# A change to a kernel

A Trainium2 kernel in raw Bass. Each change is traced through the code before it is run; then its result is given, and at the end why.

## The inputs

From the reference program:

~~~python
kernel_name = 'mk_dlrm_tower_d1_rec_r8_26dc84'
~~~

The reference program's inputs, by name, type and shape:

~~~text
dense_ctx: float32 [512, 16]
ids: int32 [512, 26]
tbl_0: float32 [125000, 32]
tbl_1: float32 [1250, 32]
tbl_2: float32 [12500, 32]
tbl_3: float32 [125000, 32]
tbl_4: float32 [125000, 32]
tbl_5: float32 [12500, 32]
tbl_6: float32 [12500, 32]
tbl_7: float32 [125000, 32]
tbl_8: float32 [12500, 32]
tbl_9: float32 [125000, 32]
tbl_10: float32 [12500, 32]
tbl_11: float32 [125000, 32]
tbl_12: float32 [125000, 32]
tbl_13: float32 [1250, 32]
tbl_14: float32 [1000, 32]
tbl_15: float32 [1250, 32]
tbl_16: float32 [12500, 32]
tbl_17: float32 [12500, 32]
tbl_18: float32 [1250, 32]
tbl_19: float32 [1250, 32]
tbl_20: float32 [1000, 32]
tbl_21: float32 [1000, 32]
tbl_22: float32 [1000, 32]
tbl_23: float32 [1250, 32]
tbl_24: float32 [1250, 32]
tbl_25: float32 [1250, 32]
W_top1: float32 [272, 512]
b_top1: float32 [512]
W_top2: float32 [512, 256]
b_top2: float32 [256]
W_top3: float32 [256, 1]
L0_rec_W1: float32 [128, 26, 26]
L0_rec_b1: float32 [128]
L0_rec_W2: float32 [128, 128, 26]
L0_rec_b2: float32 [128]
~~~

## The kernel

This version passes the check below. Parts that the changes do not touch are left out, as marked.

~~~python
import concourse.bass as bass
from concourse import mybir
from contextlib import ExitStack
B, F, K, H = 512, 26, 32, 128
P = 128
TILES = B // P
Q = P // K
CH = P // Q
NA, NB = 14, 12
HA, HB = NA // 2, NB // 2
ONE = F
NF = F + 1
WA, WB = 3, 2
SA, SB = WA + 1, WB + 1
QA, QB = HA * SA, HB * SB + HB // 2
IA, IB = 2 * QA, 2 * QB
PA = IA + HA * HA
PBO = IB + 1 + HB * HB
GUEST = PBO + IB + 1
B_ONE = 96
RB = B_ONE + NB
CROSS = PA + PBO
PAIRS = CROSS + NB * NA
PK = 64
XA, XB = HA + WA, HB + WB
EB = 2 * XA
EW = EB + 2 * XB
COL_ONE, COL_B = NA, NA + 1
GT = 3
GX = NB - GT
V1_COLS = ((0, PA), (PA, PBO + GT * NA), (CROSS + GT * NA, GX * NA))
D_IN, M1, M2 = 16, 512, 256
EG = 4
NE = CH // EG
PARTS = ((0, 4), (4, 12), (16, 16))
LOOKED = (20, 21)
NL, CUTS = len(LOOKED), 3
VP, VS = 125, 8
REST = B - P
BY_ACT = 2
BD_B = 2 * Q - BY_ACT
L1_TAKEN_AT = 1
BANK = 512
def pair_columns():
    half_a = [(x, (x + s - WA) % HA) for s in range(SA) for x in range(HA)]
    half_b = [(x, (x + s) % HB) for s in range(SB) for x in range(HB)] + [(x, x + SB) for x in range(HB // 2)]
    shifted = lambda pairs, f: [(x + f, y + f) for x, y in pairs]
    across = lambda f, n: [(f + x, f + n + y) for x in range(n) for y in range(n)]
    a = half_a + shifted(half_a, HA) + across(0, HA)
    b = shifted(half_b, NA) + shifted(half_b, NA + HB) + [(ONE, ONE)] + across(NA, HB)
    return a + b + [(a, NA + b) for b in range(NB) for a in range(NA)]
def build(nc, ids, tables, ids_looked, row_of, w1_xy, w1_yx, w2, b2, dense, wt1, bt1, wt2, bt2, wt3, ident_in, out):
    fp32, i32, fp16, bf16 = mybir.dt.float32, mybir.dt.int32, mybir.dt.float16, mybir.dt.bfloat16
    ALU, ACT = mybir.AluOpType, mybir.ActivationFunctionType
    ctx = ExitStack()
    with ctx:
        def sb(name, shape, dt=fp32):
            return ctx.enter_context(nc.sbuf_tensor(name, shape, dt))
        def sem(name):
            return ctx.enter_context(nc.semaphore(name))
# ... lines 61 to 65 left out
        TA = sb("TA", [PA, 1 + NB, P])
        TB = sb("TB", [GUEST, NA + 1, P])
        PTA = sb("PTA", [PK + IA, HA, P])
# ... lines 69 to 75 left out
        Fw = sb("Fw", [H, F, CROSS])
        Fa = sb("Fa", [H, 2 * XA, NB, 2 * XA])
# ... lines 78 to 85 left out
        ident = sb("identity", [P, P])
        lids = sb("looked_ids", [VP, NL, REST], i32)
        lids16 = sb("looked_ids_fp16", [VP, NL, REST], fp16)
        row_no = sb("row_no", [VP, VS])
        tab = sb("tab", [VP, NL, VS, K])
# ... lines 91 to 102 left out
        Y = sb("Y", [1, B])
        def in_place_of(tensor, start, shape):
            axes = "abcd"[:len(tensor.shape) - 1]
            flat = tensor[0:shape[0]].rearrange(f"p {' '.join(axes)} -> p ({' '.join(axes)})")
            return flat[:, start:start + shape[1] * shape[2]].rearrange("p (x y) -> p x y", y=shape[2])
        wA = in_place_of(Fa, 0, [PA, NB, H])
        wB = in_place_of(Fa, NB * H, [GUEST, NA, H])
        hd = in_place_of(w2s, 0, [P, M1 // P, B])
        h1 = in_place_of(Fb, 0, [P, M1 // P, P])
        h2 = in_place_of(Fb, M1, [P, M2 // P, P])
        Z = in_place_of(Fb, M1 + M2, [P, 2, P])
        scrap = sb("scrap", [1, 1])
        ps = [ctx.enter_context(nc.psum_tensor(f"ps{i}", [P, BANK], fp32)) for i in range(8)]
        psA, psB = ps[0:2], ps[2:4]
        psZ = ps[5], ps[4]
        psH1, psH2 = ps[6:8]
        psY = psH2[0:1, M2:M2 + P]
        psV = ps[3]
        psL = lambda t: (ps[7] if t < 3 else ps[5])[:, (t - 1) % 2 * NL * CUTS * K:((t - 1) % 2 + 1) * NL * CUTS * K]
        ids_in, pairs_in, ident_in_sb = sem("ids_in"), sem("pairs_in"), sem("identity_in")
        W2_CUTS = ((NA, NA + 4), (NA + 4, F), (0, NA // 2), (NA // 2, NA))
        w2_in = [sem(f"w2_part{n}_in") for n in range(len(W2_CUTS))]
        top_in = sem("top_in")
        lids_in, tab_in, lids_ready = sem("looked_ids_in"), sem("looked_tables_in"), sem("looked_ids_ready")
        part_cut, rest_left, hot_ready = sem("table_part_cut"), sem("table_rest_left"), sem("one_hot_ready")
        looked_done, looked_kept, looked_placed = sem("looked_up_in_psum"), sem("looked_up_in_sbuf"), sem("looked_up_placed")
        a_rows, b_rows = sem("a_rows_gathered"), [sem("b1_rows_gathered"), sem("b2_rows_gathered")]
        a_taken, b_taken = sem("a_rows_transposed"), [sem("b1_rows_transposed"), sem("b2_rows_transposed")]
        b2_in, b2_ready = sem("b2_in"), sem("b2_ready")
        cleared, ones_set, gap_set = sem("cleared"), sem("ones_set"), sem("gaps_set")
        w1_sum, w1_ready = sem("w1_summed"), sem("w1_ready")
        f_done = sem("f_in_psum")
        f_kept = [sem("f_in_sbuf_by_act"), sem("f_in_sbuf_by_dve")]
        tr_done = sem("transposed_in_psum")
        tr_kept = [sem("transposed_in_sbuf_by_act"), sem("transposed_in_sbuf_by_dve")]
        v_done, v_kept = sem("z1_weights_in_psum"), sem("z1_weights_in_sbuf")
        a_wrapped, b_wrapped = sem("a_fields_repeated"), sem("b_fields_repeated")
# ... lines 140 to 143 left out
        a_mom_done, b_mom_done = sem("a_moments_in_psum"), sem("b_moments_in_psum")
        a_mom_kept, b_mom_kept = sem("a_moments_in_sbuf"), sem("b_moments_in_sbuf")
        a1_a2_copies, fa_wrapped, fold_copies, fold_step = sem("a1_a2_copies"), sem("fa_j_repeated"), sem("fold_copies"), sem("fold_step")
        inner_folded, mixed_folded = sem("inner_weights_folded"), sem("mixed_weights_folded")
        gram_in, guests_in, w_guests_in = sem("gram_in"), sem("guests_in"), sem("guest_weights_in")
        z_done, z_kept = sem("z_in_psum"), sem("z_in_sbuf")
        h1_done, h1_kept = sem("h1_in_psum"), sem("h1_in_sbuf")
# ... lines 151 to 153 left out
        out_done = sem("out_written")
        by_dve = [n % 2 == 1 and n < 14 for n in range(F)]
        taken = lambda n: sum(d == by_dve[n] for d in by_dve[:n + 1])
        f_order = list(range(NA, F)) + list(range(NA))
        def in_banks(slots):
            return [slots[i:i + 4] for i in range(0, len(slots), 4)]
        early = in_banks([("PB", j) for j in range(NA, F)]) + in_banks([("PA", j) for j in range(NA)])
        late = in_banks([("A", j) for j in range(NA, F)]) + in_banks([("B", j) for j in range(NA)])
        banks = early + late
        weights_by_dve = [n >= len(early) and (n - len(early)) % 2 == 1 for n in range(len(banks))]
        weights_taken = lambda n: sum(d == weights_by_dve[n] for d in weights_by_dve[:n + 1])
        block = ctx.enter_context(nc.Block())
        def view(tensor, start, steps):
            base = tensor[:]
            return bass.AP(base.tensor, base.offset + start, [list(base.ap[0])] + ([[s, n] for s, n in steps if n > 1] or [[1, 1]]))
        def diagonal_a(copy, q):
            part = slice(q * K, (q + 1) * K)
            src = ex[part, :, 0:2 * XA].rearrange("p c (u f) -> p c u f", u=2)[:, :, :, WA:]
            return copy(bd[part, :, q, 0:NA].rearrange("p c (u f) -> p c u f", u=2), src)
        def diagonal_b(copy, q, u):
            part, e0, col = slice(q * K, (q + 1) * K), EB + u * XB, COL_B + u * HB
            return copy(bd[part, :, q, col:col + HB], ex[part, :, e0:e0 + HB])
        def take_f(copy, n):
            j, bank = f_order[n], ps[n % 8]
            copy(Fw[:, j, :], bank[:, 0:CROSS])
            if j < NA:
                mixed = bank[:, CROSS:PAIRS].rearrange("h (b u a) -> h b u a", b=NB, u=2)
                to = Fa[:, j // HA * XA + WA + j % HA].rearrange("h b (u a) -> h b u a", u=2)
                copy(to[:, :, :, 0:WA], mixed[:, :, :, HA - WA:])
                return copy(to[:, :, :, WA:], mixed)
            j -= NA
            mixed = bank[:, CROSS:PAIRS].rearrange("h (u b a) -> h u b a", u=2, a=NA)
            to = Fb[:, j // HB * XB + j % HB].rearrange("h (u b) a -> h u b a", u=2)
            copy(to[:, :, HB:, :], mixed[:, :, 0:WB, :])
            return copy(to[:, :, 0:HB, :], mixed)
        def take_moments(copy, kind, k):
            def put(dst, rows, start, n, col, row=0):
                src = (psA if kind == "A" else psB)[k % 2][row:row + rows, 0:EG * Q * NF]
                return copy(dst[start:start + rows].rearrange("p j (q c) -> p c q j", q=Q)[:, k * EG:(k + 1) * EG],
                            src.rearrange("p (c q j) -> p c q j", c=EG, q=Q)[:, :, :, col:col + n])
            if kind == "A":
                put(TA, PA, 0, 1 + NB, COL_ONE)
                put(PTA, IA, 0, HA, 0)
                return put(PTA, IA, PK, HA, HA)
            put(inner, IB + 1, 0, NB, COL_B)
            put(TB, PBO, 0, NA + 1, 0)
            return put(b_one, NB, 0, NA, 0, B_ONE)
        def take_weights(copy, n):
            src = ps[4 + n % 4][:].rearrange("p (s h) -> p s h", h=H)
            runs = []
            for s, (kind, j) in enumerate(banks[n]):
                if kind == "A":
                    place = (wA, 0, PA, j - NA)
                elif kind == "B":
                    place = (wB, 0, PBO, j)
                elif kind == "PA":
                    place = (wPA, j // HA * PK, IA, j % HA)
                else:
                    place = (w_inner, 0, IB + 1, j - NA)
                if runs and runs[-1][1][:3] == place[:3]:
                    runs[-1][2] += 1
                else:
                    runs.append([s, place, 1])
            for s, (dst, start, rows, at), count in runs:
                i = copy(dst[start:start + rows, at:at + count, :], src[0:rows, s:s + count, :])
            return i
        by_half = lambda t: t[:].rearrange("h (u j) b a -> h u j (b a)", u=2)
        @block.sync
        def _(sp):
            sp.dma_start(idx[:], ids.rearrange("(t p) f -> p t f", p=P)).then_inc(ids_in, 16)
            for n, (lo, hi) in enumerate(W2_CUTS):
                sp.dma_start(w2s[:, lo:hi, :], w2[:, lo:hi, :]).then_inc(w2_in[n], 16)
            sp.dma_start(t1[:, 0:2, :], wt1[0:2 * P, :].rearrange("(s p) n -> p s n", p=P)).then_inc(top_in, 16)
            sp.dma_start(t1[0:D_IN, 2, :], wt1[2 * P:2 * P + D_IN, :]).then_inc(top_in, 16)
            sp.dma_start(t2[:], wt2.rearrange("(s p) n -> p s n", p=P)).then_inc(top_in, 16)
            sp.dma_start(t3[:], wt3).then_inc(top_in, 16)
            sp.dma_start(c1[:], bt1).then_inc(top_in, 16)
            sp.dma_start(c2[:], bt2).then_inc(top_in, 16)
            sp.dma_start(den[:], dense).then_inc(top_in, 16)
            sp.wait_ge(tr_kept[0], len(early))
            sp.wait_ge(mixed_folded, 2)
            sp.dma_start(wB[PBO:GUEST, 0:NB, :], w_inner[:]).then_inc(w_guests_in, 16)
            with sp.Fori(NE, NE * TILES + 1, NE) as count:
                sp.wait_ge(b_mom_kept, count)
                sp.wait_ge(z_kept, count)
                sp.dma_start(TB[PBO:GUEST, 0:NB, :], inner[:]).then_inc(guests_in, 16)
                sp.dma_start(TB[PBO:PBO + GT * NA, NA, :], b_one[0:GT]).then_inc(gram_in, 16)
                sp.dma_start(gram[:], b_one[GT:NB]).then_inc(gram_in, 16)
            sp.wait_ge(y_kept, TILES)
            sp.dma_start(out, Y[:]).then_inc(out_done, 16)
            sp.wait_ge(out_done, 16)
        @block.gpsimd
        def _(pool):
            nc.gpsimd.memset(PTA[32:PK], 0.0).then_inc(gap_set, 1)
            pool.wait_ge(ids_in, 16)
            for t in range(TILES):
                for f in range(F):
                    if t > 0 and f in LOOKED:
                        continue
                    if t > 0 and f == 0:
                        pool.wait_ge(a_taken, t)
                    if t > 0 and f in (NA, max(LOOKED) + 1):
                        pool.wait_ge(b_taken[(f - NA) // HB], t)
                    nc.gpsimd.indirect_dma_start(
                        rows[:, f, :], None, tables[f],
                        bass.IndirectOffsetOnAxis(ap=idx[:, t, f:f + 1], axis=0),
                    ).then_inc(a_rows if f < NA else b_rows[(f - NA) // HB], 16)
        @block.vector
        def _(dve):
# ... lines 263 to 265 left out
            dve.wait_ge(w1_sum, 1)
            for c, step, n in ((WA * HA, QA, HA), (PA, QB, HB), (PA + IB, 1, 1)):
                for_both = [(step, 2), (1, n)] if n > 1 else [(1, 1)]
                nc.vector.tensor_copy(view(w1s, c, for_both), view(w1a, c, for_both)).then_inc(w1_ready, 1)
            nc.vector.memset(prod[:, :, PA + IB:PA + IB + 1], 1.0).then_inc(ones_set, 1)
            dve.wait_ge(cleared, 1)
            for q in range(Q):
                nc.vector.memset(bd[q * K:(q + 1) * K, :, q, COL_ONE:COL_ONE + 1], 1.0).then_inc(ones_set, 1)
            nc.vector.memset(wPA[32:PK], 0.0).then_inc(ones_set, 1)
            nc.vector.memset(prod[:, :, PA + PBO:PA + B_ONE], 0.0).then_inc(ones_set, 1)
            def one_hot(steps):
                for n in steps:
                    if n == 0:
                        dve.wait_ge(tab_in, 16 * (1 + NL))
                        dve.wait_ge(lids_ready, 1)
                    l, v = divmod(n, VS)
                    nc.vector.tensor_scalar(hot[:, l, v, :], lids16[:, l, :], row_no[:, v:v + 1], None,
                                            ALU.is_equal).then_inc(hot_ready, 1)
            def table_rest(n):
                dve.wait_ge(part_cut, n + 1)
                if n > 0:
                    dve.wait_ge(rest_left, n)
                nc.vector.tensor_tensor(rest[:], (rest if n else tab)[:], cuts[:, :, :, n, :],
                                        ALU.subtract).then_inc(rest_left, 1)
            hot_steps = {1: range(0, 4), 3: range(4, 10), 5: range(10, 12), 9: range(12, 14), 13: range(14, 16)}
            for n in range(F):
                if by_dve[n]:
                    one_hot(hot_steps.get(n, ()))
                    if n in (7, 11):
                        table_rest(n // 4 - 1)
                    dve.wait_ge(f_done, n + 1)
                    take_f(nc.vector.tensor_copy, n).then_inc(f_kept[1], 1)
            dve.wait_ge(b2_in, 16)
            nc.vector.tensor_scalar(b2k[:], b2s[:], float(K), None, ALU.mult).then_inc(b2_ready, 1)
            def circle(c0, chunks, col, e0, wrap, shifts, n):
                return nc.vector.tensor_tensor(
                    view(prod, c0 * (PA + RB) + col, [(PA + RB, chunks), (n, shifts), (1, n)]),
                    view(ex, c0 * EW + e0, [(EW, chunks), (0, shifts), (1, n)]),
                    view(ex, c0 * EW + e0 - wrap, [(EW, chunks), (1, shifts), (1, n)]), ALU.mult)
            def across(c0, chunks, col, e0, e1, n):
                return nc.vector.tensor_tensor(
                    view(prod, c0 * (PA + RB) + col, [(PA + RB, chunks), (n, n), (1, n)]),
                    view(ex, c0 * EW + e0, [(EW, chunks), (1, n), (0, n)]),
                    view(ex, c0 * EW + e1, [(EW, chunks), (0, n), (1, n)]), ALU.mult)
            def halves(lo, hi, width):
                first = 0 if width == XA else EB
                return ex[:, :, first:first + 2 * width].rearrange("p c (u f) -> p c u f", u=2)[:, :, :, lo:hi]
            def arrive_a(t):
                dve.wait_ge(a_rows, 16 * NA * t + 16 * NA)
                for u in range(2):
                    i = nc.vector.transpose(ex[:, :, u * XA + WA:(u + 1) * XA].rearrange("p c f -> p f c"),
                                            rows[:, u * HA:(u + 1) * HA, :])
                i.then_inc(a_taken, 1)
            def part_a(t, used):
                dve.wait_ge(a_taken, t + 1)
                nc.vector.tensor_copy(halves(0, WA, XA), halves(HA, XA, XA)).then_inc(a_wrapped, 1)
                if used is not None:
                    dve.wait_ge(b_mom_done, used)
                for q in range(Q):
                    diagonal_a(nc.vector.tensor_copy, q).then_inc(bd_a, 1)
                across(0, CH, IA, WA, XA + WA, HA)
                dve.wait_ge(a_wrapped, t + 1)
                for u in range(2):
                    i = circle(0, CH, u * QA, u * XA + WA, WA, SA, HA)
                i.then_inc(a_prods, 1)
            def arrive_b(u, t):
                e0 = EB + u * XB
                if u == 0:
                    dve.wait_ge(b_rows[0], 16 * HB * t + 16 * HB)
                else:
                    dve.wait_ge(b_rows[1], 16 * (HB - NL) * t + 16 * HB)
                nc.vector.transpose(ex[:, :, e0:e0 + HB].rearrange("p c f -> p f c"),
                                    rows[:, NA + u * HB:NA + (u + 1) * HB, :]).then_inc(b_taken[u], 1)
                dve.wait_ge(b_taken[u], t + 1)
                nc.vector.tensor_copy(ex[:, :, e0 + HB:e0 + XB], ex[:, :, e0:e0 + WB]).then_inc(b_wrapped, 1)
            def inside_b(u, c0, chunks):
                e0, col, c = EB + u * XB, PA + u * QB, slice(c0, c0 + chunks)
                one = PA + B_ONE + u * HB
                nc.vector.tensor_copy(prod[:, c, one:one + HB], ex[:, c, e0:e0 + HB])
                nc.vector.tensor_tensor(prod[:, c, col + SB * HB:col + QB], ex[:, c, e0:e0 + SB],
                                        ex[:, c, e0 + SB:e0 + HB], ALU.mult)
                return circle(c0, chunks, col, e0, 0, SB, HB)
            def place_looked(t):
                if isinstance(t, int) and t == 0:
                    return
                nc.vector.tensor_copy(rows[:, LOOKED[0]:LOOKED[0] + NL, :].rearrange("p f k -> p (f k)"),
                                      looked[:, bass.ds(t, 1), :, :].rearrange("p t f k -> p (t f k)")
                                      ).then_inc(looked_placed, 1)
                dve.wait_ge(looked_placed, t)
            def part_b(t):
# ... lines 356 to 372 left out
                dve.wait_ge(b1_prods, t + 1)
                dve.wait_ge(b_prods, len(PARTS) * t + len(PARTS))
            def first_layer(t):
                dve.wait_ge(h1_done, t + 1)
                nc.vector.tensor_tensor(h1[:], psH1[:].rearrange("p (m n) -> p m n", n=P),
                                        hd[:, :, bass.ds(t * P, P)], ALU.add).then_inc(h1_sum, 1)
                dve.wait_ge(h1_sum, t + 1)
                nc.vector.tensor_scalar(h1[:], h1[:], 0.0, None, ALU.max).then_inc(h1_kept, 1)
            def add(to, steps, source, start, source_steps):
                dst = view(Fw, to, steps)
                return nc.vector.tensor_tensor(dst, dst, view(source, start, source_steps), ALU.add)
            def fold_a(base, n_j, source, start, sj, sx, sy, second):
                full = SA - second
                at, shift = (WA * sx, sy) if not second else (WA * sy, sx)
                return add(base, [(CROSS, n_j), (HA, full), (1, HA)],
                           source, start + at, [(sj, n_j), (shift, full), (sx + sy, HA)])
            def fold_b(base, n_j, source, start, sj, sx, sy, second):
                shift = sy if second else sx
                add(base + second * HB, [(CROSS, n_j), (HB, SB - second), (1, HB)],
                    source, start + second * shift, [(sj, n_j), (shift, SB - second), (sx + sy, HB)])
                return add(base + SB * HB, [(CROSS, n_j), (1, HB // 2)],
                           source, start + SB * shift, [(sj, n_j), (sx + sy, HB // 2)])
            AJ, BJ = NB * 2 * XA, 2 * XB * NA
            def fold_inside_b(second):
                fold_b((NA + HB) * CROSS + PA, HB, Fb1, 0, 1, XB * HB, HB, second)
                return fold_b(NA * CROSS + PA + QB, HB, Fb2, 0, XB, HB * XB, 1, second)
            def fold_inside_a(second):
                fold_a(HA * CROSS, HA, Fa1, 0, 1, XA * HA, HA, second)
                return fold_a(QA, HA, Fa2, 0, XA, HA * XA, 1, second)
            def fold_mixed_a(second, half_pairs):
                if half_pairs:
                    for u in range(2):
                        i = fold_a(NA * CROSS + u * QA, NB, Fa, u * XA * (AJ + 1), 2 * XA, AJ, 1, second)
                    return i
                first, other = ((1, HA), (AJ, HA)) if second else ((AJ, HA), (1, HA))
                return add(NA * CROSS + IA, [(CROSS, NB), (HA, HA), (1, HA)], Fa,
                           (XA + WA) * AJ + WA if second else WA * AJ + XA + WA, [(2 * XA, NB), first, other])
            def fold_mixed_b(second, half_pairs):
                if half_pairs:
                    for u in range(2):
                        i = fold_b(PA + u * QB, NA, Fb, u * XB * (BJ + NA), 1, BJ, NA, second)
                    return i
                first, other = ((NA, HB), (BJ, HB)) if second else ((BJ, HB), (NA, HB))
                return add(PA + IB + 1, [(CROSS, NA), (HB, HB), (1, HB)], Fb,
                           XB * BJ if second else XB * NA, [(1, NA), first, other])
            dve.wait_ge(f_kept[0], sum(not d for d in by_dve[:NB]))
            dve.wait_ge(f_kept[1], sum(by_dve[:NB]))
            nc.vector.tensor_copy(by_half(Fb)[:, :, HB:XB], by_half(Fb)[:, :, 0:WB])
            b_across = Fw[:, NA:F, PA + IB + 1:CROSS]
            for u, to in enumerate((Fb1, Fb2)):
                src = b_across[:, u * HB:(u + 1) * HB].rearrange("h j (x y) -> h j x y", y=HB)
                nc.vector.tensor_copy(to[:, 0:HB, 0:HB, 0:HB], src)
                if u == 0:
                    nc.vector.tensor_copy(to[:, 0:HB, HB:XB, :], src[:, :, 0:WB, :])
                else:
                    nc.vector.tensor_copy(to[:, 0:HB, :, HB:XB], src[:, :, :, 0:WB])
                i = nc.vector.tensor_copy(to[:, HB:XB, 0:HB, 0:HB], src[:, 0:WB])
            i.then_inc(fold_copies, 1)
            dve.wait_ge(fold_copies, 1)
# ... lines 432 to 441 left out
            def take_b_moments(k, count):
                dve.wait_ge(b_mom_done, count)
                take_moments(nc.vector.tensor_copy, "B", k).then_inc(b_mom_kept, 1)
            dve.wait_ge(f_kept[0], F - sum(by_dve))
            dve.wait_ge(f_kept[1], sum(by_dve))
            fold_mixed_a(0, True)
            fold_mixed_a(0, False).then_inc(fold_step, 1)
            for k in range(NE):
                take_b_moments(k, k + 1)
                if k == NE - 1:
                    for t in range(1, TILES):
                        dve.wait_ge(looked_done, t)
                        nc.vector.tensor_reduce(looked[:, t, :, :],
                                                psL(t).rearrange("p (l s k) -> p l k s", l=NL, s=CUTS),
                                                mybir.AxisListType.X, ALU.add).then_inc(looked_kept, 1)
                    dve.wait_ge(looked_kept, TILES - 1)
                if k == 0:
                    fold_mixed_b(0, True)
                if k == 1:
                    fold_mixed_b(0, False).then_inc(fold_step, 1)
                if k == 2:
                    dve.wait_ge(fa_wrapped, 1)
                    dve.wait_ge(fold_step, 3)
                    fold_mixed_a(1, True)
                if k == 3:
                    fold_mixed_a(1, False).then_inc(mixed_folded, 1)
                if k == 4:
                    dve.wait_ge(fold_step, 4)
                    fold_mixed_b(1, True)
                if k == 5:
                    fold_mixed_b(1, False).then_inc(mixed_folded, 1)
            arrive_a(1)
            for n in range(len(banks)):
                if weights_by_dve[n]:
                    dve.wait_ge(tr_done, n + 1)
                    take_weights(nc.vector.tensor_copy, n).then_inc(tr_kept[1], 1)
            part_a(1, NE)
            part_b(1)
            for k in range(NE):
                take_b_moments(k, NE + k + 1)
                if k == L1_TAKEN_AT:
                    first_layer(0)
            with dve.Fori(2, TILES) as t:
                arrive_a(t)
                part_a(t, NE * t)
                part_b(t)
                for k in range(NE):
                    take_b_moments(k, NE * t + (k + 1))
                    if k == L1_TAKEN_AT:
                        first_layer(t - 1)
            for m in range(M1 // P):
                dve.wait_ge(h1_done, TILES + m)
                nc.vector.tensor_tensor(h1[:, m, :], ps[m][:, 0:P], hd[:, m, B - P:B], ALU.add).then_inc(h1_sum, 1)
        @block.scalar
        def _(act):
            act.dma_start(w1a[:], w1_xy).then_inc(pairs_in, 16)
            act.dma_start(w1b[:], w1_yx).then_inc(pairs_in, 16)
            act.dma_start(ident[:], ident_in).then_inc(ident_in_sb, 16)
            act.dma_start(lids[:], ids_looked[:, P:B].partition_broadcast(VP)).then_inc(lids_in, 16)
            act.dma_start(row_no[:], row_of).then_inc(tab_in, 16)
            act.dma_start(b2s[:], b2).then_inc(b2_in, 16)
            for l, f in enumerate(LOOKED):
                act.dma_start(tab[:, l], tables[f].rearrange("(p v) k -> p v k", p=VP)).then_inc(tab_in, 16)
            act.wait_ge(lids_in, 16)
            nc.scalar.copy(lids16[:], lids[:]).then_inc(lids_ready, 1)
            def table_part(n):
                if n == 0:
                    act.wait_ge(tab_in, 16 * (1 + NL))
                else:
                    act.wait_ge(rest_left, n)
                nc.scalar.copy(cuts[:, :, :, n, :], (rest if n else tab)[:]).then_inc(part_cut, 1)
            for n in range(F):
                if not by_dve[n]:
                    act.wait_ge(f_done, n + 1)
                    take_f(nc.scalar.copy, n).then_inc(f_kept[0], 1)
                if n in (4, 8, 12):
                    table_part(n // 4 - 1)
            act.wait_ge(f_kept[1], sum(by_dve))
            act.wait_ge(f_kept[0], F - sum(by_dve))
            for u, to in enumerate((Fa1, Fa2)):
                src = Fw[:, u * HA:(u + 1) * HA, IA:PA].rearrange("h j (x y) -> h j x y", y=HA)
                main = to[:, :, WA:, :] if u == 0 else to[:, :, :, WA:]
                nc.scalar.copy(main[:, WA:], src)
                if u == 0:
                    nc.scalar.copy(to[:, WA:, 0:WA, :], src[:, :, HA - WA:, :])
                else:
                    nc.scalar.copy(to[:, WA:, :, 0:WA], src[:, :, :, HA - WA:])
                i = nc.scalar.copy(main[:, 0:WA], src[:, HA - WA:])
            i.then_inc(a1_a2_copies, 1)
            act.wait_ge(v_done, 1)
            for s, (_, n) in enumerate(V1_COLS):
                i = nc.scalar.copy(v1[0:n, s, :], psV[0:n, s * H:(s + 1) * H])
            i.then_inc(v_kept, 1)
            act.wait_ge(top_in, 7 * 16)
            for m in range(M1 // P):
                act.wait_ge(hd_done, m + 1)
                nc.scalar.activation(hd[:, m, :], ps[4 + m][:], ACT.Identity, bias=c1[:, m:m + 1]).then_inc(hd_kept, 1)
                if m == M1 // P - 2:
                    nc.scalar.copy(by_half(Fa)[:, :, 0:WA], by_half(Fa)[:, :, HA:XA]).then_inc(fa_wrapped, 1)
            def take_a_moments(k, count):
                act.wait_ge(a_mom_done, count)
                take_moments(nc.scalar.copy, "A", k).then_inc(a_mom_kept, 1)
            def take_z(s, count):
                act.wait_ge(z_done, count)
                nc.scalar.activation(Z[:, s, :], psZ[s][:, 0:P], ACT.Identity,
                                     bias=b2k[:] if s else 0.0).then_inc(z_kept, NE // 2)
            def take_h2(t):
                act.wait_ge(h2_done, t + 1)
                for m in range(M2 // P):
                    i = nc.scalar.activation(h2[:, m, :], psH2[:, m * P:(m + 1) * P], ACT.Relu, bias=c2[:, m:m + 1])
                i.then_inc(h2_kept, 1)
            def take_y(t):
                act.wait_ge(y_done, t + 1)
                nc.scalar.copy(Y[:, bass.ds(t * P, P)], psY).then_inc(y_kept, 1)
            def take_weights_of(group):
                for n in group:
                    if not weights_by_dve[n]:
                        act.wait_ge(tr_done, n + 1)
                        take_weights(nc.scalar.copy, n).then_inc(tr_kept[0], 1)
            act.wait_ge(ones_set, 1 + Q + 2)
            take_weights_of(range(len(early)))
            act.wait_ge(gap_set, 1)
            act.wait_ge(cleared, 1)
            act.wait_ge(v_kept, 1)
            nc.scalar.copy(scrap[:], v1[0:1, 0, 0:1]).then_inc(z_kept, NE)
            def diagonal_b2(t):
                act.wait_ge(b_taken[1], t + 1)
                for q in range(BY_ACT):
                    diagonal_b(nc.scalar.copy, q, 1).then_inc(bd_act, 1)
            diagonal_b2(0)
            for k in range(NE):
                take_a_moments(k, k + 1)
            take_weights_of(range(len(early), len(banks)))
            act.wait_ge(b2_ready, 1)
            take_z(1, 1)
            diagonal_b2(1)
            take_z(0, 2)
            with act.Fori(0, TILES - 2) as t:
                for k in range(NE):
                    take_a_moments(k, NE * t + (NE + k + 1))
                take_h2(t)
                take_z(1, 2 * t + 3)
                take_y(t)
                diagonal_b2(t + 2)
                take_z(0, 2 * t + 4)
            for k in range(NE):
                take_a_moments(k, NE * (TILES - 1) + k + 1)
            take_h2(TILES - 2)
# ... lines 590 to 595 left out
            for m in range(M2 // P):
                act.wait_ge(h2_done, TILES + m)
                nc.scalar.activation(h2[:, m, :], ps[6 + m][:, 0:P], ACT.Relu, bias=c2[:, m:m + 1]).then_inc(h2_kept, 1)
            act.wait_ge(y_done, TILES)
            nc.scalar.copy(Y[:, B - P:B], psZ[1][0:1, 0:P]).then_inc(y_kept, 1)
        @block.tensor
        def _(pe):
            pe.wait_ge(w1_ready, 3)
            for n, j in enumerate(f_order):
# ... lines 605 to 609 left out
                nc.tensor.matmul(ps[n % 8][:, 0:PAIRS], w2s[:, j, :], w1s[:],
                                 start=True, stop=True).then_inc(f_done, 1)
            pe.wait_ge(ident_in_sb, 16)
            n = F - 8 + 1
# ... lines 614 to 617 left out
            pe.wait_ge(top_in, 7 * 16)
            for m in range(M1 // P):
                pe.wait_ge(f_kept[by_dve[F - 6 + m]], taken(F - 6 + m))
                nc.tensor.matmul(ps[4 + m][:], t1[0:D_IN, 2, m * P:(m + 1) * P], den[:],
                                 start=True, stop=True).then_inc(hd_done, 1)
            def moments(k, tile, reuse):
                if k == 0:
                    pe.wait_ge(bd_a, Q * tile + Q)
                    pe.wait_ge(bd_b, BD_B * tile + BD_B)
                    pe.wait_ge(bd_act, BY_ACT * tile + BY_ACT)
                    pe.wait_ge(a_prods, tile + 1)
                    pe.wait_ge(b1_prods, tile + 1)
                for n, (c0, _) in enumerate(PARTS):
                    if k * EG == c0:
                        pe.wait_ge(b_prods, len(PARTS) * tile + (n + 1))
                for bank, col, n, done, kept in ((psA[k % 2], 0, PA, a_mom_done, a_mom_kept),
                                                 (psB[k % 2], PA, RB, b_mom_done, b_mom_kept)):
                    if reuse is not None:
                        pe.wait_ge(kept, reuse)
                    for e in range(EG):
                        c = k * EG + e
                        i = nc.tensor.matmul(bank[0:n, e * Q * NF:(e + 1) * Q * NF], prod[:, c, col:col + n],
                                             bd[:, c, :, :], start=True, stop=True)
                    i.then_inc(done, 1)
            def z2_layer(t):
                pe.wait_ge(a_mom_kept, NE * t + NE)
                pe.wait_ge(b_mom_kept, NE * t + NE)
                pe.wait_ge(z_kept, NE * t + NE)
                terms = ([(wA[:, j, :], TA[:, 1 + j, :]) for j in range(NB)] +
                         [(wPA[:, j, :], PTA[:, j, :]) for j in range(HA)] +
                         [(wB[0:PBO, j, :], TB[0:PBO, j, :]) for j in range(NB, NA)] +
                         [(wB[:, j, :], TB[:, j, :]) for j in range(NB)])
                for n, (w, x) in enumerate(terms):
                    if n == len(terms) - NB:
                        pe.wait_ge(guests_in, 16 * t + 16)
                    i = nc.tensor.matmul(psZ[1][:, 0:P], w, x, start=(n == 0), stop=(n == len(terms) - 1))
                i.then_inc(z_done, 1)
            def z1_layer(t):
                nc.tensor.matmul(psZ[0][:, 0:P], v1[0:PA, 0, :], TA[:, 0, :], start=True, stop=False)
                pe.wait_ge(gram_in, 32 * t + 32)
                n = V1_COLS[1][1]
                nc.tensor.matmul(psZ[0][:, 0:P], v1[0:n, 1, :], TB[0:n, NA, :], start=False, stop=False)
                i = nc.tensor.matmul(psZ[0][:, 0:P], v1[0:GX * NA, 2, :], gram[:], start=False, stop=True)
                i.then_inc(z_done, 1)
            def layer1(t):
                for s, kept in ((1, NE + NE // 2), (0, 2 * NE)):
                    pe.wait_ge(z_kept, NE * t + kept)
                    for m in range(M1 // P):
                        i = nc.tensor.matmul(psH1[:, m * P:(m + 1) * P], t1[:, s, m * P:(m + 1) * P], Z[:, s, :],
                                             start=(s == 1 and m == 0), stop=(s == 0 and m == M1 // P - 1))
                i.then_inc(h1_done, 1)
            def layer2(t):
                pe.wait_ge(h1_kept, t + 1)
                for m in range(M2 // P):
                    for s in range(M1 // P):
                        i = nc.tensor.matmul(psH2[:, m * P:(m + 1) * P], t2[:, s, m * P:(m + 1) * P], h1[:, s, :],
                                             start=(s == 0), stop=(s == M1 // P - 1))
                i.then_inc(h2_done, 1)
            def layer3(t):
                pe.wait_ge(h2_kept, t + 1)
                for s in range(M2 // P):
                    i = nc.tensor.matmul(psY, t3[:, s:s + 1], h2[:, s, :], start=(s == 0), stop=(s == M2 // P - 1))
                i.then_inc(y_done, 1)
            def transpose_weights(group):
                for n in group:
                    if n < 4:
                        pe.wait_ge(hd_kept, n + 1)
                    else:
                        pe.wait_ge(tr_kept[weights_by_dve[n - 4]], weights_taken(n - 4))
                    for s, (kind, j) in enumerate(banks[n]):
                        c, m = {"A": (0, PA), "B": (PA, PBO), "PA": (0, IA), "PB": (PA, IB + 1)}[kind]
                        i = nc.tensor.transpose(ps[4 + n % 4][0:m, s * H:(s + 1) * H], Fw[:, j, c:c + m], ident[:])
                    i.then_inc(tr_done, 1)
            in_b = len(in_banks(range(NB)))
            pe.wait_ge(inner_folded, 1)
            transpose_weights(range(in_b))
            pe.wait_ge(inner_folded, 2)
            transpose_weights(range(in_b, len(early)))
            pe.wait_ge(hot_ready, NL * VS)
            pe.wait_ge(part_cut, CUTS)
            pe.wait_ge(tr_kept[0], weights_taken(5))
            for t in range(1, TILES):
                for l in range(NL):
                    o = psL(t)[:, l * CUTS * K:(l + 1) * CUTS * K]
                    for v in range(VS):
                        i = nc.tensor.matmul(o, hot[:, l, v, (t - 1) * P:t * P],
                                             cuts[:, l, v].rearrange("p s k -> p (s k)"), start=(v == 0), stop=(v == VS - 1))
                i.then_inc(looked_done, 1)
            pe.wait_ge(v_kept, 1)
            pe.wait_ge(ones_set, 1 + Q + 2)
            for k in range(NE):
                moments(k, 0, k - 1 if k >= 2 else None)
            pe.wait_ge(looked_kept, TILES - 1)
            for count, kind in ((1, "A"), (2, "B")):
                pe.wait_ge(mixed_folded, count)
                transpose_weights([n for n, slots in enumerate(banks) if slots[0][0] == kind])
            for kept, by in ((tr_kept[0], False), (tr_kept[1], True)):
                pe.wait_ge(kept, sum(d == by for d in weights_by_dve))
            pe.wait_ge(w_guests_in, 16)
            z2_layer(0)
            z1_layer(0)
            with pe.Fori(0, TILES - 1) as t:
                layer1(t)
                for k in range(NE):
                    moments(k, t + 1, NE * t + (NE + max(0, k - 1)))
                layer2(t)
                z2_layer(t + 1)
                layer3(t)
                z1_layer(t + 1)
            last = NE * (TILES - 1)
            for s, kept in ((1, last + NE + NE // 2), (0, last + 2 * NE)):
                pe.wait_ge(z_kept, kept)
                for m in range(M1 // P):
                    i = nc.tensor.matmul(ps[m][:, 0:P], t1[:, s, m * P:(m + 1) * P], Z[:, s, :],
                                         start=(s == 1), stop=(s == 0))
                    if s == 0:
                        i.then_inc(h1_done, 1)
            for s in range(M1 // P):
                pe.wait_ge(h1_kept_act, s + 1)
                for m in range(M2 // P):
                    i = nc.tensor.matmul(ps[6 + m][:, 0:P], t2[:, s, m * P:(m + 1) * P], h1[:, s, :],
                                         start=(s == 0), stop=(s == M1 // P - 1))
                    if s == M1 // P - 1:
                        i.then_inc(h2_done, 1)
            for s in range(M2 // P):
# ... lines 743 to 745 left out
def kernel(**inputs):
# ... lines 747 to 774 left out
    ap = {n: nc.dram_tensor(n, v.shape, mybir.dt.from_np(v.dtype), kind="ExternalInput").ap() for n, v in arrays.items()}
    out = nc.dram_tensor("y", (1, B), mybir.dt.float32, kind="ExternalOutput").ap()
# ... lines 777 to 781 left out
~~~

## The check

Each version is built for the chip and then run in the instruction-level simulator with its race detector on. The run must end, and the outputs must be finite and agree with the reference within bounds. A version can fail by a data race, a semaphore race, a deadlock, NaN or inf, wrong values, a read of memory that it has not written, or a refusal by the build. The simulator fills memory that was never written with NaN and refuses most reads of bytes that still belong to an earlier tile. The race detector takes semaphore waits and drains, with what follows from them, as order. Queue order serves between TensorE's matmuls and transposes, except in the row-tile case below; on another engine it does not order a compute instruction's write after an earlier compute instruction's read, whatever the distance. It also counts as data races, when nothing orders them, two engines on one PSUM bank and 32-partition quadrant, reads included; two matmuls from different row tiles of one tiling mode into one bank and quadrant; and two Pool instructions in which different Q7 cores both read or both write the same 16 partitions, the cores being counted from each operand's start partition. A wait on an engine's compute instruction covers its earlier compute instructions. Most reads of SBUF or PSUM bytes last written under another tensor's name are refused, padding included.

## Change 1, to the kernel above

~~~diff
--- before.py
+++ after.py
@@ -123,7 +123,7 @@
         W2_CUTS = ((NA, NA + 4), (NA + 4, F), (0, NA // 2), (NA // 2, NA))
         w2_in = [sem(f"w2_part{n}_in") for n in range(len(W2_CUTS))]
         top_in = sem("top_in")
-        lids_in, tab_in, lids_ready = sem("looked_ids_in"), sem("looked_tables_in"), sem("looked_ids_ready")
+        lids_in, row_no_in, tab_in, lids_ready = sem("looked_ids_in"), sem("row_numbers_in"), sem("looked_tables_in"), sem("looked_ids_ready")
         part_cut, rest_left, hot_ready = sem("table_part_cut"), sem("table_rest_left"), sem("one_hot_ready")
         looked_done, looked_kept, looked_placed = sem("looked_up_in_psum"), sem("looked_up_in_sbuf"), sem("looked_up_placed")
         a_rows, b_rows = sem("a_rows_gathered"), [sem("b1_rows_gathered"), sem("b2_rows_gathered")]
@@ -223,6 +223,11 @@
             sp.dma_start(idx[:], ids.rearrange("(t p) f -> p t f", p=P)).then_inc(ids_in, 16)
             for n, (lo, hi) in enumerate(W2_CUTS):
                 sp.dma_start(w2s[:, lo:hi, :], w2[:, lo:hi, :]).then_inc(w2_in[n], 16)
+                if n == 0:
+                    sp.dma_start(lids[:], ids_looked[:, P:B].partition_broadcast(VP)).then_inc(lids_in, 16)
+                    sp.dma_start(row_no[:], row_of).then_inc(row_no_in, 16)
+            for l, f in enumerate(LOOKED):
+                sp.dma_start(tab[:, l], tables[f].rearrange("(p v) k -> p v k", p=VP)).then_inc(tab_in, 16)
             sp.dma_start(t1[:, 0:2, :], wt1[0:2 * P, :].rearrange("(s p) n -> p s n", p=P)).then_inc(top_in, 16)
             sp.dma_start(t1[0:D_IN, 2, :], wt1[2 * P:2 * P + D_IN, :]).then_inc(top_in, 16)
             sp.dma_start(t2[:], wt2.rearrange("(s p) n -> p s n", p=P)).then_inc(top_in, 16)
@@ -276,7 +281,7 @@
             def one_hot(steps):
                 for n in steps:
                     if n == 0:
-                        dve.wait_ge(tab_in, 16 * (1 + NL))
+                        dve.wait_ge(row_no_in, 16)
                         dve.wait_ge(lids_ready, 1)
                     l, v = divmod(n, VS)
                     nc.vector.tensor_scalar(hot[:, l, v, :], lids16[:, l, :], row_no[:, v:v + 1], None,
@@ -287,11 +292,11 @@
                     dve.wait_ge(rest_left, n)
                 nc.vector.tensor_tensor(rest[:], (rest if n else tab)[:], cuts[:, :, :, n, :],
                                         ALU.subtract).then_inc(rest_left, 1)
-            hot_steps = {1: range(0, 4), 3: range(4, 10), 5: range(10, 12), 9: range(12, 14), 13: range(14, 16)}
+            hot_steps = {3: range(0, 6), 5: range(6, 10), 7: range(10, 13), 11: range(13, 16)}
             for n in range(F):
                 if by_dve[n]:
                     one_hot(hot_steps.get(n, ()))
-                    if n in (7, 11):
+                    if n in (9, 13):
                         table_rest(n // 4 - 1)
                     dve.wait_ge(f_done, n + 1)
                     take_f(nc.vector.tensor_copy, n).then_inc(f_kept[1], 1)
@@ -448,7 +453,7 @@
             fold_mixed_a(0, False).then_inc(fold_step, 1)
             for k in range(NE):
                 take_b_moments(k, k + 1)
-                if k == NE - 1:
+                if k == NE - 2:
                     for t in range(1, TILES):
                         dve.wait_ge(looked_done, t)
                         nc.vector.tensor_reduce(looked[:, t, :, :],
@@ -497,16 +502,10 @@
             act.dma_start(w1a[:], w1_xy).then_inc(pairs_in, 16)
             act.dma_start(w1b[:], w1_yx).then_inc(pairs_in, 16)
             act.dma_start(ident[:], ident_in).then_inc(ident_in_sb, 16)
-            act.dma_start(lids[:], ids_looked[:, P:B].partition_broadcast(VP)).then_inc(lids_in, 16)
-            act.dma_start(row_no[:], row_of).then_inc(tab_in, 16)
             act.dma_start(b2s[:], b2).then_inc(b2_in, 16)
-            for l, f in enumerate(LOOKED):
-                act.dma_start(tab[:, l], tables[f].rearrange("(p v) k -> p v k", p=VP)).then_inc(tab_in, 16)
-            act.wait_ge(lids_in, 16)
-            nc.scalar.copy(lids16[:], lids[:]).then_inc(lids_ready, 1)
             def table_part(n):
                 if n == 0:
-                    act.wait_ge(tab_in, 16 * (1 + NL))
+                    act.wait_ge(tab_in, 16 * NL)
                 else:
                     act.wait_ge(rest_left, n)
                 nc.scalar.copy(cuts[:, :, :, n, :], (rest if n else tab)[:]).then_inc(part_cut, 1)
@@ -514,7 +513,10 @@
                 if not by_dve[n]:
                     act.wait_ge(f_done, n + 1)
                     take_f(nc.scalar.copy, n).then_inc(f_kept[0], 1)
-                if n in (4, 8, 12):
+                if n == 0:
+                    act.wait_ge(lids_in, 16)
+                    nc.scalar.copy(lids16[:], lids[:]).then_inc(lids_ready, 1)
+                if n in (6, 10, 14):
                     table_part(n // 4 - 1)
             act.wait_ge(f_kept[1], sum(by_dve))
             act.wait_ge(f_kept[0], F - sum(by_dve))
@@ -536,8 +538,6 @@
             for m in range(M1 // P):
                 act.wait_ge(hd_done, m + 1)
                 nc.scalar.activation(hd[:, m, :], ps[4 + m][:], ACT.Identity, bias=c1[:, m:m + 1]).then_inc(hd_kept, 1)
-                if m == M1 // P - 2:
-                    nc.scalar.copy(by_half(Fa)[:, :, 0:WA], by_half(Fa)[:, :, HA:XA]).then_inc(fa_wrapped, 1)
             def take_a_moments(k, count):
                 act.wait_ge(a_mom_done, count)
                 take_moments(nc.scalar.copy, "A", k).then_inc(a_mom_kept, 1)
@@ -560,6 +560,7 @@
                         take_weights(nc.scalar.copy, n).then_inc(tr_kept[0], 1)
             act.wait_ge(ones_set, 1 + Q + 2)
             take_weights_of(range(len(early)))
+            nc.scalar.copy(by_half(Fa)[:, :, 0:WA], by_half(Fa)[:, :, HA:XA]).then_inc(fa_wrapped, 1)
             act.wait_ge(gap_set, 1)
             act.wait_ge(cleared, 1)
             act.wait_ge(v_kept, 1)
@@ -639,7 +640,13 @@
                         i = nc.tensor.matmul(bank[0:n, e * Q * NF:(e + 1) * Q * NF], prod[:, c, col:col + n],
                                              bd[:, c, :, :], start=True, stop=True)
                     i.then_inc(done, 1)
-            def z2_layer(t):
+            def weights_kept(kinds):
+                n = max(n for n, slots in enumerate(banks) if slots[0][0] in kinds)
+                for by in (False, True):
+                    pe.wait_ge(tr_kept[by], sum(d == by for d in weights_by_dve[:n + 1]))
+            def z2_layer(t, first=False):
+                if first:
+                    weights_kept(("A",))
                 pe.wait_ge(a_mom_kept, NE * t + NE)
                 pe.wait_ge(b_mom_kept, NE * t + NE)
                 pe.wait_ge(z_kept, NE * t + NE)
@@ -648,7 +655,11 @@
                          [(wB[0:PBO, j, :], TB[0:PBO, j, :]) for j in range(NB, NA)] +
                          [(wB[:, j, :], TB[:, j, :]) for j in range(NB)])
                 for n, (w, x) in enumerate(terms):
+                    if first and n == NB + HA:
+                        weights_kept(("B",))
                     if n == len(terms) - NB:
+                        if first:
+                            pe.wait_ge(w_guests_in, 16)
                         pe.wait_ge(guests_in, 16 * t + 16)
                     i = nc.tensor.matmul(psZ[1][:, 0:P], w, x, start=(n == 0), stop=(n == len(terms) - 1))
                 i.then_inc(z_done, 1)
@@ -711,10 +722,7 @@
             for count, kind in ((1, "A"), (2, "B")):
                 pe.wait_ge(mixed_folded, count)
                 transpose_weights([n for n, slots in enumerate(banks) if slots[0][0] == kind])
-            for kept, by in ((tr_kept[0], False), (tr_kept[1], True)):
-                pe.wait_ge(kept, sum(d == by for d in weights_by_dve))
-            pe.wait_ge(w_guests_in, 16)
-            z2_layer(0)
+            z2_layer(0, first=True)
             z1_layer(0)
             with pe.Fori(0, TILES - 1) as t:
                 layer1(t)
~~~

### Trace

1. Hunks in order.
- A semaphore `row_no_in` is added beside `lids_in`, `tab_in` and `lids_ready`.
- SP now loads `lids` and `row_no` after the first `w2s` cut, and the two `tab` tables after the last cut.
- `one_hot` step 0 waits `row_no_in` 16 instead of `tab_in`.
- `hot_steps` is re-spread, and the DVE guard for `table_rest(n // 4 - 1)` goes from (7, 11) to (9, 13).
- The `looked` reduction moves from k == NE - 1 to k == NE - 2.
- ACT loses its `lids`, `row_no` and `tab` loads and the early `lids16` copy. `table_part(0)` waits `tab_in` 16 * NL.
- The `lids16` copy moves after n == 0, and the ACT guard for `table_part(n // 4 - 1)` goes from (4, 8, 12) to (6, 10, 14).
- The Fa wrap copy moves from the `hd` loop to after the early weights.
- `z2_layer` gains `first`, with `weights_kept`. The blanket `tr_kept` and `w_guests_in` waits before it go.

2. New loads. `lids_in` gets 16 from one DMA and ACT waits 16. `row_no_in` gets 16 from one DMA and DVE waits 16. `tab_in` gets NL = 2 DMAs, 32 in all, and ACT waits `16 * NL` = 32. Each wait is for the full total of its semaphore, which the Trainium skill's page on DMA bandwidth and descriptors requires before data counts as landed. No partial count is used.

3. `lids16`. ACT handles n = 0 (`by_dve[0]` is False), then copies `lids` and increments `lids_ready`. DVE's first `one_hot` is at n = 3 and waits `lids_ready` 1. ACT needs only `f_done` 1 for that copy, so it comes. The steps 0-5, 6-9, 10-12 and 13-15 make 16 = NL * VS, which matches PE's `hot_ready` wait. All the keys 3, 5, 7 and 11 are odd and below 14, so DVE visits them.

4. Do the indices of the table cuts still come out as 0, 1, 2 for ACT and 0, 1 for DVE? ACT first:
- n = 6: 6 // 4 - 1 = 0.
- n = 10: 10 // 4 - 1 = 1.
- n = 14: 14 // 4 - 1 = 2.
So ACT keeps parts 0, 1, 2.
DVE before the change: 7 // 4 - 1 = 0 and 11 // 4 - 1 = 1.
DVE after the change: 9 // 4 - 1 = 2 - 1 = 1, and 13 // 4 - 1 = 3 - 1 = 2.
DVE therefore calls `table_rest(1)` and `table_rest(2)`, and never `table_rest(0)`.

5. Follow `table_rest(1)` at n = 9 on DVE. The code runs `dve.wait_ge(part_cut, n + 1)`, which is `part_cut` >= 2, then `dve.wait_ge(rest_left, 1)`. `rest_left` is incremented only at the end of `table_rest`, on DVE itself. `part_cut` is incremented only by `table_part` on ACT.
- ACT at n = 6 runs `table_part(0)`: it waits `tab_in` 32, copies, and `part_cut` = 1.
- ACT at n = 10 takes F matrix 10 if `f_done` reaches 11, then runs `table_part(1)`, which waits `rest_left` >= 1.
- `rest_left` is 0, because DVE has run no `table_rest`.
ACT holds at `rest_left` 1 and DVE holds at `part_cut` 2. Even with `part_cut` at 2, DVE's next wait is on an increment that only DVE's later instruction would give.

6. Could an omitted line release either side? The omitted DVE lines 263 to 265 precede the F loop. Both the wait and its only printed source show the same pairing, and PE's later `part_cut` wait of `CUTS` = 3 fits three ACT increments. `rest_left` is raised in no printed line outside `table_rest`. PE then stalls too: it reuses eight banks in the f loop (lines 605 to 609 are left out), and its later steps need `part_cut` 3 and the folds that DVE performs after this loop. SP waits for `tr_kept[0]`, which ACT never raises to 7. Nothing can end.

7. Remaining places, briefly: the reduction at k = 6. `psL` uses ps[7] and ps[5]. Early weights n = 3 (ps[7]) and n = 5 (ps[5]) are taken before the lookups by `weights_taken(5)` = 6. Moments use ps[0] to ps[3]. DVE has already passed `b_mom_done`, which follows the lookups in PE order. The move would be harmless.

8. Fa wrap copy. It writes rows 0:WA of each half, while `fold_mixed_a(0, ...)` reads rows from WA on. `fold_mixed_a(1, True)` waits `fa_wrapped`. The late weights that overwrite Fa follow `mixed_folded`, hence this copy. Its new place needs only the early transposes, whose printed waits are `inner_folded` and `hd_kept` (lines 432 to 441 are left out). No cycle shows here.

9. `z2_layer(0, first=True)`. There are 14 banks: 0-6 early, 7-9 "A", 10-13 "B". `weights_kept(("A",))` has n = 9 and waits `tr_kept[0]` >= 9 and `tr_kept[1]` >= 1. The operands match: wB is first read at term 19, after counts 11 and 3, and the guests are awaited. The output is `psZ[1]` = ps[4]. Bank n = 12 was transposed to ps[4 + 0] = ps[4] and is read by DVE, since (12 - 7) is odd. The third DVE take is not awaited before the first z2 matmul writes ps[4], and `b_mom_kept` 8 comes earlier in DVE's order. That is a bank race as well, but it lies after both the table cuts and the moments.

10. Ranking. The missing `table_rest(0)` stops ACT and DVE inside the first F loop on every schedule. The ps[4] race would need execution to reach `z2_layer(0)`, which requires `part_cut` 3 first, so it is never reached. No earlier race appears in the moved loads. The forecast is a deadlock, with DVE waiting on `part_cut` 2 and ACT on `rest_left` 1.

Verdict before the run: it deadlocks (chance of passing: 2 in 100).

### Result

The version deadlocked.

~~~text
DeadlockException: Deadlock detected!
simulate(): machine quiescent with 25 timeline(s) still parked — deadlock:
  core 0 I-1216: parked on SemWait { wait: SyncWait { sync_type: semaphore, id: 133, ant_name: Some("f_in_sbuf_by_dve"), wait_mode: sem_ge_imm, wait_value: Some(5), wait_reg: None }, receive_overhead_ns: 29 }
  core 0 I-170: parked on SemWait { wait: SyncWait { sync_type: semaphore, id: 121, ant_name: Some("a_rows_transposed"), wait_mode: sem_ge_imm, wait_value: Some(1), wait_reg: None }, receive_overhead_ns: 8 }
  core 0 I-442: parked on SemWait { wait: SyncWait { sync_type: semaphore, id: 112, ant_name: Some("table_part_cut"), wait_mode: sem_ge_imm, wait_value: Some(2), wait_reg: None }, receive_overhead_ns: 11 }
  core 0 I-69: parked on SemWait { wait: SyncWait { sync_type: semaphore, id: 135, ant_name: Some("transposed_in_sbuf_by_act"), wait_mode: sem_ge_imm, wait_value: Some(7), wait_reg: None }, receive_overhead_ns: 0 }
  core 0 I-895: parked on SemWait { wait: SyncWait { sync_type: semaphore, id: 113, ant_name: Some("table_rest_left"), wait_mode: sem_ge_imm, wait_value: Some(1), wait_reg: None }, receive_overhead_ns: 8 }
[cut]
~~~

## Trying a fix

Steps 4 and 5 found it: I-442 is DVE parked on `table_part_cut` 2, I-895 is ACT parked on `table_rest_left` 1. The repair must supply indices 0 and 1 at n = 9 and 13. Step 9's race on ps[4] is mended too, before z2.

~~~diff
--- before.py
+++ after.py
@@ -298,5 +298,5 @@
                     one_hot(hot_steps.get(n, ()))
                     if n in (9, 13):
-                        table_rest(n // 4 - 1)
+                        table_rest(n // 4 - 2)
                     dve.wait_ge(f_done, n + 1)
                     take_f(nc.vector.tensor_copy, n).then_inc(f_kept[1], 1)
@@ -648,4 +648,6 @@
                 if first:
                     weights_kept(("A",))
+                    n = max(n for n in range(len(banks)) if n % 4 == 0)
+                    pe.wait_ge(tr_kept[weights_by_dve[n]], weights_taken(n))
                 pe.wait_ge(a_mom_kept, NE * t + NE)
                 pe.wait_ge(b_mom_kept, NE * t + NE)
~~~

ACT's parts 0, 1, 2 at n = 6, 10, 14 now alternate with DVE's rests 0, 1 at n = 9, 13, so every count arrives. The added wait is `tr_kept[1]` >= 3, which covers bank 12 in ps[4]; DVE raises it without needing z2. Bank 13 in ps[5] stays covered before `z1_layer`. The main risk is a left-out line that reuses the moved buffers or orders the Fa copy. Chance of passing: 88 in 100.

The patched version passed the check.

The run confirms that indices 0 and 1 end the deadlock; the patched version was not run on a chip. The patch cures the cycle, and the moved loads and copies stay. The `tr_kept[1]` wait gives up the overlap of z2's first matmuls with DVE's last takes. No run tested that wait alone, so its need rests on the code.

## Why change 1 failed

The deciding rule comes from the code: a `wait_ge` holds its engine until the count is reached, and here each engine's increment lies behind its own wait on the other engine's. Before the change the DVE guards (7, 11) gave 0 and 1, which let the handshake start. A chip would hang too: the Trainium skill's page on debugging hangs names an unsatisfiable set of semaphore waits as a cause.

The trace in hindsight. Steps 4 and 5 decided it.

Step 3, "ACT needs only `f_done` 1 for that copy", is false: `act.wait_ge(lids_in, 16)` stands before it too. Step 8, "whose printed waits are `inner_folded` and `hd_kept`", is incomplete: early banks 4 to 6 also wait on `tr_kept[0]`, and ACT waits `ones_set` before it takes the early weights. Neither touches the forecast.

Step 9's second fault recounts correctly from the code. No run showed it: the failing version stops before `z2_layer(0)`, and the patched version already has the wait for DVE's third take. The blanket `tr_kept` waits had kept z2 off ps[4] before the change.

Step 6 rested partly on left-out lines; the message settles that nothing there releases the cycle. The failing run never reaches the moves of steps 7 and 8; the patched version keeps both and passes.

To carry over. When guards that schedule a step at chosen loop indices are moved, recompute every index expression under them on both engines, and confirm that every index the handshake needs is issued in its order, and that no wait's increment lies behind that same wait, directly or through the other engine's waits.
